# A change to a kernel

A Trainium2 kernel in Tile for eight cores. Each change is traced through the code before it is run; then its result is given, and at the end why.

## The inputs

From the reference program:

~~~python
kernel_name = 'mk_xattn_ffn_d1_seqx_r4_ccf8cf'
~~~

The reference program's inputs, by name, type and shape, before any split over the cores:

~~~text
x: bfloat16 [4, 512, 512]
ctx_1024: bfloat16 [4, 512, 256]
L0_xattn_in_proj_w: bfloat16 [512, 256]
L0_xattn_conv_w: bfloat16 [512, 4]
L0_xattn_conv_b: bfloat16 [512]
L0_xattn_x_proj_w: bfloat16 [48, 512]
L0_xattn_dt_proj_w: bfloat16 [512, 16]
L0_xattn_dt_proj_b: bfloat16 [512]
L0_xattn_A_log: bfloat16 [512, 16]
L0_xattn_D: bfloat16 [512]
L0_ffn_w_gate: bfloat16 [2048, 512]
L0_ffn_w_up: bfloat16 [2048, 512]
L0_ffn_w_down: bfloat16 [512, 2048]
~~~

## The kernel

This version passes the check below. Parts that the changes do not touch are left out, as marked.

~~~python
import concourse.bass as bass
from concourse import mybir
F32 = mybir.dt.float32
BF = mybir.dt.bfloat16
AF = mybir.ActivationFunctionType
ALU = mybir.AluOpType
PSUM = bass.MemoryType.PSUM
P = 128
L = 512
NS = 16
CH = 128
NCH = L // CH
SEG = CH + 2
HN = 8
CHUNKS = [(c * 128, 128) for c in range(4)]
NK = len(CHUNKS)
LAST = NK - 1
TOK = 64
LAT = 180
TICK = 3413.3
T0 = 8408
FILL_FROM = 30000
OFF = {"POOL": 350, "SP": 1000}
PATIENCE = 300
GATE_OFF = -270
GATE_POOL = (0, 1, 2, 3)
SAME = 100
START = {"ACT": 13000, "DVE": 13200, "POOL": 12600, "PE": 13000, "SP": 13000, "DMA": 18000}
BC_T = [13500, 14300, 15600, 17400, 19000]
R_PRIO = [5, 12, 20, 25, 60]
W_PRIO = [-45, 85, -35]
BC_AT = {2: -20, 3: -20}
EXP_OFF = 10
HC_ENG = {(1, 1): 'DVE', (15, 1): 'DVE', (4, 1): 'DVE', (2, 0): 'DVE', (14, 0): 'DVE', (6, 1): 'DVE', (11, 0): 'DVE', (0, 0): 'DVE', (10, 1): 'DVE', (12, 1): 'DVE', (9, 0): 'DVE'}
SPLIT = (0, 1, 2, 5, 8, 9, 11, 13, 14, 15)
BM_POOL = {8: -25, 5: 5, 2: 0, 6: -40, 1: 5, 14: 5}
GT_ENG = {3: 'DVE', 2: 'DVE'}
NPASS = [2, 2, 2, 4]
SILU = (2, 3)
FPRIO = [80, -380, 150, 210]
HEAD = [-180, -60, 120, -640]
class Task:
    def __init__(self, eng, dur, fn, deps, prio, lat, dma, ring, tmin, nolat, seq):
        self.eng, self.dur, self.fn, self.deps, self.prio = eng, dur, fn, deps, prio
        self.lat, self.dma, self.ring, self.tmin, self.nolat, self.seq = lat, dma, ring, tmin, nolat, seq
        self.start = self.done = None
class Ring:
    def __init__(self, n):
        self.n, self.order, self.readers = n, [], {}
    def release(self, task, readers):
        self.readers[task] = readers
    def ready(self):
        if len(self.order) < self.n:
            return 0
        readers = self.readers[self.order[-self.n]]
        if any(r.start is None for r in readers):
            return None
        return max(r.done for r in readers)
class Sched:
    def __init__(self, filler=None):
        self.left, self.n, self.filler, self.cols = [], 0, filler, {}
    def pe_time(self, at, cols, count=True):
        while cols > 0:
            k = int((at + T0) // TICK)
            busy = self.cols.get(k - 1, 0) >= 3060
            rate = 1 / 0.833 if not busy else 1.95 if self.cols.get(k - 2, 0) >= 3060 else 2.4
            room = (k + 1) * TICK - T0 - at
            n = min(cols, max(room * rate, 1))
            if count:
                self.cols[k] = self.cols.get(k, 0) + n
            at += n / rate
            cols -= n
        return int(at) + 1
    def fill(self, at):
        if self.filler is None or at < FILL_FROM:
            return
        while at - self.free["PE"] > 350:
            self.filler()
            self.free["PE"] = self.pe_time(self.free["PE"], 128)
    def ring(self, n):
        return Ring(n)
    def add(self, eng, dur, fn, deps, prio, lat=None, dma=None, ring=None, tmin=0, nolat=()):
        self.n += 1
        t = Task(eng, dur, fn, list(deps), prio, LAT if lat is None else lat, dma, ring, tmin, list(nolat), self.n)
        self.left.append(t)
        return t
    def ready(self, t):
        r = t.tmin
        for d in t.deps:
            if d.start is None:
                return None
            r = max(r, d.done + (0 if d in t.nolat else SAME if d.eng == t.eng and not d.dma else d.lat))
        if t.ring is not None:
            k = t.ring.ready()
            if k is None:
                return None
            r = max(r, k)
        return r
# ... lines 99 to 133 left out
EPS = 1e-5
GROUPS = [list(range(8))]
# ... lines 136 to 149 left out
def kernel(tc, ins, outs):
    nc = tc.nc
    V, S, G, T, SP = nc.vector, nc.scalar, nc.gpsimd, nc.tensor, nc.sync
    out = outs[0]
    from contextlib import ExitStack
    with ExitStack() as es:
        sb = es.enter_context(tc.tile_pool(name="sb", bufs=1))
        w1 = es.enter_context(tc.tile_pool(name="w1", bufs=2))
        pp = es.enter_context(tc.tile_pool(name="pp", bufs=2, space=PSUM))
        py = es.enter_context(tc.tile_pool(name="py", bufs=2, space=PSUM))
        pf = es.enter_context(tc.tile_pool(name="pf", bufs=1, space=PSUM))
        es.enter_context(tc.manual_schedule())
        pr_es = ExitStack()
        pr = pr_es.enter_context(tc.tile_pool(name="pr", bufs=1))
        def t(shape, dt, name):
            return sb.tile(shape, dt, name=name)
        def tp(shape, dt, name):
            return pr.tile(shape, dt, name=name)
        def flat(x):
            return x[:].rearrange("p a b -> p (a b)")
        wgT = t([P, 8, 4 * 256], BF, "wgT")
        wuT = t([P, 8, 4 * 256], BF, "wuT")
        wdT = t([P, 8, 2 * 512], BF, "wdT")
        wgs = t([P, 4, 256], BF, "wgs")
        wus = t([P, 4, 256], BF, "wus")
        wds = t([P, 2, 512], BF, "wds")
        xsend = [t([P, 8, ln // 4], BF, f"xsend{c}") for c, (_, ln) in enumerate(CHUNKS)]
        xrecv = [t([P, 8, ln // 4], BF, f"xrecv{c}") for c, (_, ln) in enumerate(CHUNKS)]
        osend = [t([TOK, 512], BF, f"osend{c}") for c in range(NK)]
        orecv = [t([TOK, 8, 512], BF, f"orecv{c}") for c in range(NK)]
        shared = [wgT[:], wuT[:], wdT[:]] + [a[:] for a in xrecv] + [a[:] for a in orecv]
        ctx_sb = tp([P, 4, 256], BF, "ctx_sb")
        W_sb = tp([P, 4, 256], BF, "W_sb")
        cw_sb = tp([P, 4, 4], BF, "cw_sb")
        cb_sb = tp([P, 4], BF, "cb_sb")
        xp_sb = tp([P, 512], BF, "xp_sb")
        dtw_sb = tp([P, 2, P], BF, "dtw_sb")
        al_sb = tp([P, 2, NS], BF, "al_sb")
        dtb_sb = tp([1, 256], BF, "dtb_sb")
        D_sb = t([P, 2], BF, "D_sb")
        xz = tp([P, 2, L], BF, "xz")
        xc = t([P, 4, 256], BF, "xc")
        wg_sb = tp([P, 2, 512], BF, "wg_sb")
        wu_sb = t([P, 2, 512], BF, "wu_sb")
        wd_sb = t([P, 4, 256], BF, "wd_sb")
        ctx_src = ins["ctx_1024"][0].rearrange("(lb p) d -> p lb d", p=P)
        ones = t([P, P], BF, "ones")
        onesd = t([P, P], BF, "onesd")
        ident = t([P, P], BF, "ident")
        V.memset(ones[:], 1.0)
        G.affine_select(
            out=ident[:], in_=ones[:], compare_op=ALU.is_equal, fill=0.0, base=0,
            pattern=[[-1, P]], channel_multiplier=1,
        )
        G.memset(xp_sb[:], 0.0)
        G.memset(dtw_sb[:], 0.0)
        hx = S.snap(S.partition_id() % 2)
        S.preload_act_table_set("silu_and_others")
        S.dma_start(
            out=xz[:], in_=ins["x"][0][bass.ds(hx * 256, 256), :].rearrange("(et p) l -> p et l", p=P)
        )
        SP.dma_start(out=W_sb[:], in_=ins["L0_xattn_in_proj_w"][:, :].rearrange("(et p) d -> p et d", p=P))
        SP.dma_start(out=cw_sb[:], in_=ins["L0_xattn_conv_w"][:, :].rearrange("(et p) k -> p et k", p=P))
        SP.dma_start(out=ctx_sb[:], in_=ctx_src)
        SP.dma_start(out=xp_sb[0:48, :], in_=ins["L0_xattn_x_proj_w"][:, :])
        SP.dma_start(out=cb_sb[:], in_=ins["L0_xattn_conv_b"][:].rearrange("(et p) -> p et", p=P))
        SP.dma_start(out=dtw_sb[:, :, 0:16], in_=ins["L0_xattn_dt_proj_w"][:, :].rearrange("(et p) r -> p et r", p=P))
        SP.dma_start(out=dtb_sb[:], in_=ins["L0_xattn_dt_proj_b"][:].unsqueeze(0))
        SP.dma_start(out=al_sb[:], in_=ins["L0_xattn_A_log"][:, :].rearrange("(et p) n -> p et n", p=P))
        SP.dma_start(out=wg_sb[:], in_=ins["L0_ffn_w_gate"][:, :].rearrange("(hb p) d -> p hb d", p=P))
        hv = V.snap(V.partition_id() % 2)
        SP.dma_start(out=wu_sb[:], in_=ins["L0_ffn_w_up"][:, :].rearrange("(hb p) d -> p hb d", p=P))
        SP.dma_start(out=wd_sb[:], in_=ins["L0_ffn_w_down"][:, :].rearrange("(db p) h -> p db h", p=P))
        SP.dma_start(out=D_sb[:], in_=ins["L0_xattn_D"][:].rearrange("(et p) -> p et", p=P))
        hs = SP.snap(SP.partition_id() % 2)
        SP.dma_start(
            out=xc[:], in_=ins["x"][0][:, bass.ds(hs * 256, 256)].rearrange("(lb p) e -> p lb e", p=P)
        )
        nsem = 3 + 2 * NK
        cc = es.enter_context(tc.collective(replica_groups=GROUPS, shared_outs=shared, sems=nsem))
        sems = list(cc.sems)
        def bcast(dst, src, sem, **kw):
            inc = cc.remote_dma_broadcast_einops(dst, src, remote_sem=sem, **kw)
            cc.wait_inc(sem, inc, acquire=[dst])
        V.memset(onesd[:], 1.0 / 512.0)
        epst = t([P, 1], F32, "epst")
        V.memset(epst[:], EPS)
        onef = t([P, 1], F32, "onef")
        V.memset(onef[:], 1.0)
        nonesd = t([P, P], BF, "nonesd")
        V.memset(nonesd[:], -1.0 / 512.0)
        xin = tp([P, 4, 3 + L], BF, "xin")
        V.memset(xin[:, :, 0:3], 0.0)
        NAB = 4
        abuf = [t([P, HN, SEG], F32, f"abuf{i}") for i in range(NAB)]
        bbuf = [t([P, HN, SEG], BF, f"bbuf{i}") for i in range(NAB)]
        for i in range(NAB):
            G.memset(abuf[i][:, :, 0:2], 0.0)
            G.memset(bbuf[i][:, :, 0:2], 0.0)
        mhalf = t([P, 2], F32, "mhalf")
        G.memset(mhalf[:], -0.5)
        nb = [0]
        slots = [(pp, "pro"), (pp, "pro"), (py, "y"), (py, "y"), (pf, "g"), (pf, "g"), (pf, "u"), (pf, "o")]
        def bank(shape, dt, at=None):
            pool, tag = slots[nb[0] % 8 if at is None else at]
            nb[0] += at is None
            return pool.tile(shape, dt, name="bk_" + tag, tag=tag, bufs=2 if tag == "g" else None)
        def transposes(blocks, ncols=1024, at=None):
            ps = bank([P, ncols], BF, at)
            for i, blk in enumerate(blocks):
                T.transpose(ps[:, i * P:(i + 1) * P], blk, ident[:])
            return ps
        ctxT = tp([P, 2, L], BF, "ctxT")
        WT = tp([P, 2, 512], BF, "WT")
        diagw = tp([P, 4, 4, P], BF, "diagw")
        xpT = tp([P, 4, P], BF, "xpT")
        dtT = tp([P, 256], BF, "dtT")
        u = tp([P, 4, L], BF, "u")
        xdbl = t([P, L], BF, "xdbl")
        delta = t([P, 2, L], F32, "delta")
        du = t([P, 2, L], BF, "du")
        uown = t([P, 2, L], BF, "uown")
        Bbc = t([P, 3, NS, CH], BF, "Bbc")
        Cbc = t([P, 3, NS, CH], BF, "Cbc")
        bc_dram = nc.dram_tensor("bc_dram", [NCH, 32, CH], BF)
        LA, LR = 128, 384
        aA = t([P, 2, LA], F32, "aA")
        aR = t([P, 2, LR], F32, "aR")
        wps = bank([P, P], F32)
        for i in range(26):
            T.matmul(wps[:], ones[:], ones[:], start=True, stop=True)
        def taps(eng, et):
            for k in range(4):
                eng.tensor_scalar(diagw[:, et, k, :], ident[:], cw_sb[:, et, k:k + 1], None, ALU.mult)
        taps(G, 3)
        taps(V, 0)
        for e2 in range(2):
            ps = transposes([W_sb[:, et, db * P:(db + 1) * P] for db in range(2) for et in (2 * e2, 2 * e2 + 1)], 512)
            dst, src = WT[:, :, e2 * 256:e2 * 256 + 256], ps[:].rearrange("p (a b) -> p a b", a=2)
            if e2 == 0:
                S.copy(dst, src)
            else:
                V.tensor_copy(dst, src)
        for lh in range(2):
            ps = transposes([ctx_sb[:, lb, db * P:(db + 1) * P] for db in range(2) for lb in range(2 * lh, 2 * lh + 2)], 512)
            dst, src = ctxT[:, :, lh * 256:lh * 256 + 256], ps[:].rearrange("p (a b) -> p a b", a=2)
            S.copy(dst, src)
        taps(V, 1)
        taps(V, 2)
        cb_f = t([P, 4], F32, "cb_f")
        V.tensor_copy(cb_f[:], cb_sb[:])
        aexp = t([P, 2, NS], F32, "aexp")
        Aneg = t([P, 2, NS], F32, "Aneg")
        def inproj_a():
            ps = bank([P, 4, LA], F32)
            for et in range(4):
                for db in range(2):
                    T.matmul(ps[:, et, :], WT[:, db, et * P:(et + 1) * P], ctxT[:, db, 0:LA], start=db == 0, stop=db == 1)
            S.copy(xin[:, 0:2, 3:3 + LA], ps[:, 0:2, :])
            V.tensor_copy(xin[:, 2:4, 3:3 + LA], ps[:, 2:4, :])
        def inproj_r(et):
            ps = bank([P, LR], F32)
            for db in range(2):
                T.matmul(ps[:], WT[:, db, et * P:(et + 1) * P], ctxT[:, db, LA:L], start=db == 0, stop=db == 1)
            if et % 2 == 0:
                S.copy(xin[:, et, 3 + LA:3 + L], ps[:])
            else:
                V.tensor_copy(xin[:, et, 3 + LA:3 + L], ps[:])
        def conv_a():
            ps = bank([P, 4, LA], F32)
            for et in range(4):
                for k in range(4):
                    T.matmul(ps[:, et, :], diagw[:, et, k, :], xin[:, et, k:k + LA], start=k == 0, stop=k == 3)
            for et in range(4):
                S.activation(u[:, et, 0:LA], ps[:, et, :], AF.Silu, bias=cb_f[:, et:et + 1])
        def conv_r(et):
            ps = bank([P, LR], F32)
            for k in range(4):
                T.matmul(ps[:], diagw[:, et, k, :], xin[:, et, LA + k:L + k], start=k == 0, stop=k == 3)
            S.activation(u[:, et, LA:L], ps[:], AF.Silu, bias=cb_f[:, et:et + 1])
        def xproj(l0, l1):
            ps = bank([P, l1 - l0], F32)
            for et in range(4):
                T.matmul(ps[:], xpT[:, et, :], u[:, et, l0:l1], start=et == 0, stop=et == 3)
            V.tensor_copy(xdbl[:, l0:l1], ps[:])
        def dtproj(ps, et, l0, l1):
            n = (l1 - l0) // P
            T.matmul(ps, dtT[:, et * P:(et + 1) * P], xdbl[:, l0:l1], start=True, stop=False)
            T.matmul(
                ps.rearrange("p (a b) -> p a b", a=n), dtb_sb[:, et * P:(et + 1) * P],
                ones[0:1, :].unsqueeze(1).to_broadcast([1, n, P]), start=False, stop=True,
            )
        def own(l0, l1):
            V.tensor_copy(uown[:, :, l0:l1], u[:, bass.ds(hv * 2, 2), l0:l1])
        def bounce(c):
            SP.dma_start(out=bc_dram[c, :, :], in_=xdbl[16:48, c * CH:(c + 1) * CH])
        def load_bc(c, which, n0=0, n1=NS):
            buf, k = (Cbc, NS) if which else (Bbc, 0)
            SP.dma_start(out=buf[:, c % 3, n0:n1, :], in_=bc_dram[c, k + n0:k + n1, :].partition_broadcast(P))
        def sp_min(a, ps):
            V.tensor_scalar(a, ps, 30.0, None, ALU.min)
        def sp_exp(a):
            S.activation(a, a, AF.Exp)
        def sp_ln(a):
            S.activation(a, a, AF.Ln, bias=onef[:, 0:1])
        def sp_end(d, ps, a):
            V.tensor_tensor(d, ps, a, ALU.max)
        def mkdu(l0, l1, eng):
            eng.tensor_tensor(du[:, :, l0:l1], delta[:, :, l0:l1], uown[:, :, l0:l1], ALU.mult)
        st = t([P, 2, 6], F32, "st")
        mv = t([P, 2, 2], F32, "mv")
        ve = t([P, 2], F32, "ve")
        rstd = t([P, 2], F32, "rstd")
        nbias = t([P, 2], F32, "nbias")
        sz = t([P, 2, L], BF, "sz")
        inproj_a()
        inproj_r(0)
        inproj_r(1)
        ps = transposes([xp_sb[:, et * P:(et + 1) * P] for et in range(4)], 512)
        V.tensor_copy(flat(xpT), ps[:])
        ps = transposes([dtw_sb[:, et, :] for et in range(2)], 256)
        V.tensor_copy(dtT[:], ps[:])
        conv_a()
        V.bn_stats(st[:, 0, :], xz[:, 0, :])
        inproj_r(2)
        inproj_r(3)
        conv_r(0)
        xproj(0, LA)
        bounce(0)
        load_bc(0, 0, 0, 8)
        load_bc(0, 0, 8, 16)
        load_bc(0, 1)
        conv_r(1)
        dtA = bank([P, 2, LA], F32)
        for et in range(2):
            dtproj(dtA[:, et, :], et, 0, LA)
        V.bn_stats(st[:, 1, :], xz[:, 1, :])
        sp_min(aA[:], dtA[:])
        for et in range(2):
            V.bn_aggr(mv[:, et, :], st[:, et, :])
        V.tensor_scalar(ve[:], mv[:, :, 1], EPS, None, ALU.add)
        G.tensor_tensor(rstd[:], ve[:], mhalf[:, 0:2], ALU.pow)
        own(0, LA)
        V.scalar_tensor_tensor(nbias[:], mv[:, :, 0], -1.0, rstd[:], ALU.mult, ALU.mult)
        conv_r(2)
        conv_r(3)
        for et in range(2):
            S.activation(sz[:, et, :], xz[:, et, :], AF.Silu, scale=rstd[:, et:et + 1], bias=nbias[:, et:et + 1])
        S.preload_act_table_set("natural_log_exp_and_others")
        xproj(LA, L)
        own(LA, L)
        bounce(1)
        load_bc(1, 0)
        load_bc(1, 1)
        dtR = [bank([P, LR], F32, at=6 + et) for et in range(2)]
        for et in range(2):
            dtproj(dtR[et][:], et, LA, L)
        ps = transposes([wg_sb[:, hb, db * P:(db + 1) * P] for db in range(4) for hb in range(2)])
        V.tensor_copy(flat(wgs), ps[:])
        S.activation(aexp[:], al_sb[:], AF.Exp)
        G.tensor_scalar(Aneg[:], aexp[:], -1.0, None, ALU.mult)
        sp_exp(aA[:])
        sp_ln(aA[:])
        sp_end(delta[:, :, 0:LA], dtA[:], aA[:])
        mkdu(0, LA, V)
        slots_ = [(c, et, hf * HN, HN) for c in range(NCH) for et in range(2) for hf in range(2)]
        def abv(g):
            return abuf[g % NAB][:], bbuf[g % NAB][:]
        def exps(j, lo=0, hi=HN):
            c, et, hf = j // 4, (j % 4) // 2, j % 2
            for n in range(lo, hi):
                nn = hf * HN + n
                src = delta[:, et, c * CH:(c + 1) * CH]
                dst = abuf[j % NAB][:, n, 2:]
                S.activation(dst, src, AF.Exp, scale=Aneg[:, et, nn:nn + 1])
        def bcv(buf, g):
            c, et, n0, nn = slots_[g]
            l0, ln = CHUNKS[c]
            return buf[:, (l0 // CH) % 3, n0:n0 + nn, l0 % CH:l0 % CH + ln]
        def bmul(g, eng, half=None):
            c, et, n0, nn = slots_[g]
            l0, ln = CHUNKS[c]
            lo, hi = (0, nn) if half is None else (half * nn // 2, (half + 1) * nn // 2)
            eng.tensor_tensor(
                abv(g)[1][:, lo:hi, 2:], du[:, et, l0:l0 + ln].unsqueeze(1).to_broadcast([P, hi - lo, ln]), bcv(Bbc, g)[:, lo:hi, :], ALU.mult,
            )
        xT = t([P, 2, L], BF, "xT")
        xd2 = t([P, 2, CH], BF, "xd2")
        diagD = t([P, 2, P], BF, "diagD")
        wgv = wgT[:].rearrange("p r (d h) -> p r d h", d=4)
        wuv = wuT[:].rearrange("p r (d h) -> p r d h", d=4)
        wdv = wdT[:].rearrange("p r (h d) -> p r h d", h=2)
        def mk_diagD():
            for et in range(2):
                V.tensor_scalar(diagD[:, et, :], ident[:], D_sb[:, et:et + 1], None, ALU.mult)
        pr_es.close()
        wk = es.enter_context(tc.tile_pool(name="wk", bufs=2, reuse_waits="tile"))
        def centred(c):
            r = xrecv[c]
            tk = CHUNKS[c][1] // 8
            def rt(i):
                return r[:].rearrange("p (b i) t -> p b i t", i=2).rearrange("p b h (e t) -> p b (h e) t", e=2)[:, :, i, :]
            xcp = pp.tile([P, 4, 4, tk], F32, name="xcp", tag="pro")
            T.matmul(xcp[:], ident[:], flat(r), start=True, stop=False)
            for j in range(4):
                T.matmul(xcp[:], nonesd[:], rt(j).unsqueeze(2).to_broadcast([P, 4, 4, tk]), start=False, stop=j == 3)
            return xcp
        def flat3(x):
            return x[:].rearrange("p a b c -> p (a b c)")
        def squares(xcp, tk):
            sq = wk.tile([P, 4, 4 * tk], BF, name="sq", tag="sq")
            S.activation(sq[:].rearrange("p d (b t) -> p b d t", b=4), xcp[:], AF.Square)
            xcn = wk.tile([P, 4, 4, tk], BF, name="xcn", tag="xcn")
            S.copy(flat3(xcn), flat3(xcp))
            return sq, xcn
        def scaled(xcn, rb, tk):
            xn = wk.tile([P, 4, 4, tk], BF, name="xn", tag="xn")
            V.tensor_tensor(xn[:], xcn[:], rb.rearrange("p (b t) -> p b t", b=4).unsqueeze(2).to_broadcast([P, 4, 4, tk]), ALU.mult)
            return xn
        def proj(ps, wv, xn, blocks):
            for i, H in enumerate(blocks):
                for d in range(4):
                    T.matmul(ps[:, i, :], wv[:, H // 2, d, (H % 2) * P:(H % 2 + 1) * P], xn[:, :, d, :], start=d == 0, stop=d == 3)
        def down(o, gt, tok, blocks, last):
            for i, H in enumerate(blocks):
                for d in range(4):
                    T.matmul(
                        o[:, :, d, :], wdv[:, H // 2, H % 2, d * P:(d + 1) * P], gt[:, i * tok:(i + 1) * tok],
                        start=False, stop=last and d == 3 and i == len(blocks) - 1,
                    )
        def residual(o, c):
            T.matmul(o[:], ident[:], flat(xrecv[c]), start=True, stop=False)
        def gather(c):
            bcast(orecv[c][:], osend[c][:], sems[3 + NK + c], repeat="R p f -> S p R f")
        def store(c):
            l0, ln = CHUNKS[c]
            tk = ln // 8
            SP.dma_start(
                out=out[:, l0:l0 + ln, :].rearrange("b (t R) d -> b t (R d)", R=8),
                in_=orecv[c][:].rearrange("p R d -> p (R d)"),
            )
        ybank = py.tile([P, 4, CH], F32, name="ybank", tag="y")
        fbank = py.tile([P, 512], F32, name="fbank", tag="y")
        sch = Sched(lambda: T.matmul(fbank[:, 0:P], ones[:], ident[:], start=True, stop=True))
        add = sch.add
        hcs, ys, hh, st_ = {}, {}, {}, {}
        ring_h, ring_hc, ring_y, ring_pp = sch.ring(3), sch.ring(3), sch.ring(4), sch.ring(2)
        ring_g, ring_u, ring_o = sch.ring(2), sch.ring(1), sch.ring(1)
        rings_wk = {}
        def wring(tag, n=2):
            return rings_wk.setdefault(tag, sch.ring(n))
        NB = len(slots_)
        def pe_transposes(key, blocks, at):
            def fn():
                st_[key] = transposes(blocks, at=at)
            return fn
        t_wu0 = add("PE", 870, pe_transposes("wu", [wu_sb[:, hb, db * P:(db + 1) * P] for db in range(4) for hb in range(2)], 4), [], -30)
        t_wd0 = add("PE", 870, pe_transposes("wd", [wd_sb[:, db, hb * P:(hb + 1) * P] for hb in range(2) for db in range(4)], 5), [], -29)
        t_xt0 = add("PE", 870, pe_transposes("xT", [xc[:, lb, et * P:(et + 1) * P] for et in range(2) for lb in range(4)], 0), [], -28)
        t_wu1 = add("ACT", 947, lambda: S.copy(flat(wus), st_["wu"][:]), [t_wu0], W_PRIO[0])
        t_wd1 = add("ACT", 947, lambda: S.copy(flat(wds), st_["wd"][:]), [t_wd0], W_PRIO[1])
        t_xT = add("ACT", 947, lambda: S.copy(
            flat(xT).rearrange("p (c s t) -> p c s t", s=8, t=16), st_["xT"][:].rearrange("p (c t s) -> p c s t", s=8, t=16),
        ), [t_xt0], W_PRIO[2])
        t_dD = add("DVE", 326, mk_diagD, [], 2)
        t_ab = [add("DVE", 468, lambda et=et: sp_min(aR[:, et, :], dtR[et][:]), [], R_PRIO[0]) for et in range(2)]
        t_se = add("ACT", 692, lambda: sp_exp(aR[:]), t_ab, R_PRIO[1])
        t_sl = add("ACT", 692, lambda: sp_ln(aR[:]), [t_se], R_PRIO[1])
        t_dl = [add("DVE", 470, lambda et=et: sp_end(delta[:, et, LA:L], dtR[et][:], aR[:, et, :]), [t_sl], R_PRIO[2]) for et in range(2)]
        t_du = add("POOL", 1640, lambda: mkdu(LA, L, G), t_dl, R_PRIO[3])
        t_tanh = add("ACT", 1283, lambda: S.preload_act_table_set("exp_and_others"), [t_sl], R_PRIO[4])
        t_exp, t_bm, t_scan, t_hc, t_carry, t_acc, t_gate = {}, {}, {}, {}, {}, {}, {}
        t_bc = {0: ([], []), 1: ([], [])}
        prio = lambda g, d=0: 10 * g + d
        def mk_wg2():
            a = add("POOL", 60, lambda: bcast(wgT[:], flat(wgs), sems[0], repeat="R p f -> S p R f"), [t_hc[1][0]], -20, dma=5825, lat=330)
            b = add("POOL", 60, lambda: bcast(wuT[:], flat(wus), sems[1], repeat="R p f -> S p R f"), [t_wu1, a], -20, dma=5825, lat=330, nolat=[a])
            return a, b
        def mk_wd2():
            return add("POOL", 60, lambda: bcast(wdT[:], flat(wds), sems[2], repeat="R p f -> S p R f"), [t_wd1, t_a2a[0]], -20, dma=5825, lat=330)
        def mk_late(c):
            free = [t_wu2] if c == 2 else [t_wd2]
            a = add("POOL", 230, lambda: G.tensor_copy(xd2[:, c % 2, :], xdbl[:, c * CH:(c + 1) * CH]), free, prio(BC_AT[c]), tmin=0)
            b = add("SP", 360, lambda: SP.dma_start(out=bc_dram[c, :, :], in_=xd2[16:48, c % 2, :]), [a], prio(BC_AT[c]), dma=46, lat=550)
            return b
        def mk_late2(c, b, bdeps, cdeps):
            tb = add("SP", 360, lambda: load_bc(c, 0), [b] + bdeps, prio(BC_AT[c], 1), dma=1589, lat=1000)
            tc_ = add("SP", 360, lambda: load_bc(c, 1), [b] + cdeps, prio(BC_AT[c], 2), dma=1589, lat=1000)
            t_bc[c] = ([tb], [tc_])
        def do_scan(g, lo, hi):
            a, b = abv(g)
            if lo == 0:
                hh[g] = wk.tile([P, HN, SEG], BF, name="h", tag="h", bufs=3)
            V.tensor_tensor_scan(
                hh[g][:, lo:hi, :].rearrange("p n s -> p (n s)"), a[:, lo:hi, :].rearrange("p n s -> p (n s)"),
                b[:, lo:hi, :].rearrange("p n s -> p (n s)"), 0.0, ALU.mult, ALU.add,
            )
        def do_hc(g, part, eng):
            c, et, n0, nn = slots_[g]
            if part == 0:
                hcs[g] = wk.tile([P, nn, CHUNKS[c][1]], BF, name="hc", tag="hc", bufs=3)
            lo, hi = part * nn // 2, (part + 1) * nn // 2
            eng.tensor_tensor(hcs[g][:, lo:hi, :], hh[g][:, lo:hi, 2:], bcv(Cbc, g)[:, lo:hi, :], ALU.mult)
        def do_carry(g):
            c, et, n0, nn = slots_[g]
            ln = CHUNKS[c][1]
            h = hh[g]
            G.tensor_copy(bbuf[g % NAB][:, :, 1], h[:, :, ln + 1])
        def do_acc(g, part):
            c, et, n0, nn = slots_[g]
            l0, ln = CHUNKS[c]
            if n0 == 0 and part == 0:
                ys[c, et] = ybank[:, (2 * c + et) % 4, 0:ln]
                T.matmul(ys[c, et], diagD[:, et, :], uown[:, et, l0:l0 + ln], start=True, stop=False)
            lo, hi = part * nn // 2, (part + 1) * nn // 2
            for n in range(lo, hi):
                T.matmul(ys[c, et], ident[:], hcs[g][:, n, :], start=False, stop=n0 + n == NS - 1)
        def do_gate1(c, et):
            l0, ln = CHUNKS[c]
            gt = st_["gt", c, et] = wk.tile([P, ln], BF, name="gt", tag="gt")
            V.tensor_tensor(
                gt[:].rearrange("p (s t) -> p s t", s=8), ys[c, et].rearrange("p (t s) -> p s t", s=8),
                sz[:, et, l0:l0 + ln].rearrange("p (t s) -> p s t", s=8), ALU.mult,
            )
        def do_gate2(c, et, eng=V):
            l0, ln = CHUNKS[c]
            eng.tensor_tensor(
                xsend[c][:].rearrange("p s (e t) -> p s e t", e=2)[:, :, et, :],
                st_["gt", c, et][:].rearrange("p (s t) -> p s t", s=8),
                xT[:, et, l0:l0 + ln].rearrange("p (s t) -> p s t", s=8), ALU.add,
            )
        lsrc = {}
        t_a2a = {}
        for g in range(NB):
            c, et, n0, nn = slots_[g]
            l0, ln = CHUNKS[c]
            ch = l0 // CH
            if g == 2:
                t_wg2, t_wu2 = mk_wg2()
            if g == 4:
                t_wd2 = mk_wd2()
            if g in (8, 12):
                b = mk_late(ch)
                old = [x for x in range(4)] if ch == 3 else []
                mk_late2(ch, b, [y for x in old for y in t_bm[x]], [y for x in old for y in t_hc[x]])
            dep = [t_scan[g - 4][-1]] + t_dl if g >= 4 else []
            ed = t_exp[g] = [add("ACT", 586, lambda g=g, k=k: exps(g, 2 * k, 2 * k + 2), dep, prio(g, EXP_OFF)) for k in range(4)]
            bd = ([t_scan[g - 4][-1]] if g >= 4 else []) + t_bc[ch][0]
            bd += [t_du] if g >= 4 else []
            tb0 = BC_T[g % 2] if g < 4 else BC_T[3] if g < 8 else 0
            if g in BM_POOL:
                b1 = add("POOL", 1107, lambda g=g: bmul(g, G, 0), bd, prio(g, BM_POOL[g]), tmin=tb0)
                t_bm[g] = [b1, add("POOL", 1107, lambda g=g: bmul(g, G, 1), bd + [b1], prio(g, BM_POOL[g]), tmin=tb0, nolat=[b1])]
            else:
                t_bm[g] = [add("DVE", 602, lambda g=g: bmul(g, V), bd, prio(g, -12), tmin=tb0)]
            cr = [t_carry[g - 4]] if g >= 4 else []
            ns = 2 if g in SPLIT else 1
            t_scan[g] = []
            for k in range(ns):
                lo, hi = k * HN // ns, (k + 1) * HN // ns
                t_scan[g].append(add(
                    "DVE", 49 + int((hi - lo) * SEG / .48), lambda g=g, lo=lo, hi=hi: do_scan(g, lo, hi),
                    ed[lo // 2:hi // 2] + t_bm[g] + cr + (t_scan[g][-1:]), prio(g), ring=ring_h if k == 0 else None, nolat=t_scan[g][-1:],
                ))
            t_hc[g] = []
            for part in range(2):
                e = HC_ENG.get((g, part), "POOL")
                t_hc[g].append(add(
                    e, 1107 if e == "POOL" else 335, lambda g=g, part=part, e=e: do_hc(g, part, G if e == "POOL" else V),
                    [t_scan[g][0 if part == 0 else -1]] + t_bc[ch][1] + ([t_hc[g][0]] if part else []), prio(g, 3), ring=ring_hc if part == 0 else None,
                    tmin=BC_T[2] if g < 4 else BC_T[4] if g < 8 else 0, nolat=[t_hc[g][0]] if part else [],
                ))
            rel = list(t_hc[g])
            if g < 12:
                t_carry[g] = add("POOL", 151, lambda g=g: do_carry(g), [t_scan[g][-1]], prio(g, 1))
                rel.append(t_carry[g])
            ring_h.release(t_scan[g][0], rel)
            first = n0 == 0
            for part in range(2):
                d = [t_hc[g][part]] + ([t_dD] + t_acc.get(g - 1, []) if first and part == 0 else [t_acc[g][0]] if part else t_acc[g - 1])
                t_acc.setdefault(g, []).append(add(
                    "PE", int(.833 * ln * (nn // 2 + (first and part == 0))), lambda g=g, part=part: do_acc(g, part), d, prio(g, -200),
                    ring=ring_y if first and part == 0 else None,
                ))
                if first and part == 0:
                    ystart = t_acc[g][0]
            ring_hc.release(t_hc[g][0], t_acc[g])
            if n0 + nn == NS:
                if c in GATE_POOL:
# ... lines 639 to 649 left out
                        "POOL", 60, lambda c=c: bcast(xrecv[c][:], xsend[c][:], sems[3 + c], rearrange="R p S f -> S p R f"),
# ... lines 651 to 653 left out
        W_RDY = [t_wu2, t_wd2]
        t_out = []
        def build_ffn(c, pr0):
# ... lines 657 to 661 left out
            W = nblk * tok
            s = {}
            cnt = [0]
            def p(head=False):
                cnt[0] += 1
                return (pr0 if not head else HEAD[c]) + cnt[0] * .01
            def wt(key, shape, dt=BF, tag=None, bufs=None):
                s[key] = wk.tile(shape, dt, name=tag or key, tag=tag or key, **({"bufs": bufs} if bufs else {}))
                return s[key]
            pdma = [t_a2a[c]]
            def f_xcp():
                s["xcp"] = centred(c)
            a_xcp = add("PE", int(.833 * 1280 * f), f_xcp, pdma, p(True), ring=ring_pp)
            def f_sq():
                S.activation(wt("sq", [P, 4, tok])[:].rearrange("p d (b t) -> p b d t", b=4), s["xcp"][:], AF.Square)
            a_sq = add("ACT", int(264 * f), f_sq, [a_xcp], p(True), ring=wring("sq"))
            def f_xcn():
                S.copy(flat3(wt("xcn", [P, 4, 4, tk])), flat3(s["xcp"]))
            a_xcn = add("ACT", int(264 * f), f_xcn, [a_xcp], p(True), ring=wring("xcn"))
            ring_pp.release(a_xcp, [a_sq, a_xcn])
            def f_var():
                s["var"] = pp.tile([P, tok], F32, name="var", tag="pro")
                for i in range(4):
                    T.matmul(s["var"][0:tok, 0:1], s["sq"][:, i, :], onesd[:, 0:1], start=i == 0, stop=i == 3)
            a_var = add("PE", 120, f_var, [a_sq], p(True), ring=ring_pp)
            wring("sq").release(a_sq, [a_var])
            def f_vee():
                S.activation(wt("vee", [tok, 1], F32)[:], s["var"][0:tok, 0:1], AF.Identity, bias=epst[0:tok, 0:1])
            a_vee = add("ACT", 145, f_vee, [a_var], p(True), ring=wring("vee"))
            ring_pp.release(a_var, [a_vee])
            def f_rs():
                G.tensor_tensor(wt("dg", [tok, 1])[:], s["vee"][:], mhalf[0:tok, 0:1], ALU.pow)
            a_dg = add("POOL", 505, f_rs, [a_vee], p(True), ring=wring("dg"))
            wring("vee").release(a_vee, [a_dg])
            def f_rb():
                s["rb"] = pp.tile([P, tok], F32, name="rb", tag="pro")
                T.matmul(s["rb"][:], s["dg"][:, 0:1].to_broadcast([tok, P]), ident[0:tok, 0:tok], start=True, stop=True)
            a_rb = add("PE", 60, f_rb, [a_dg], p(True), ring=ring_pp)
            wring("dg").release(a_dg, [a_rb])
            def f_xn():
                s["xn"] = scaled(s["xcn"], s["rb"][:], tk)
# ... lines 703 to 705 left out
            def f_proj(kind, q, part):
                half = nblk // 2
                if part == 0:
                    if kind == "g":
                        s[kind, q] = pf.tile([P, nblk, tok], F32, name="g", tag="g", bufs=2)[:]
                    elif npass == 4 and q % 2:
                        s[kind, q] = ybank[:, q // 2 * 2:q // 2 * 2 + 2, :].rearrange("p a (b k) -> p (a b) k", k=tok)
                    else:
                        s[kind, q] = pf.tile([P, nblk, tok], F32, name="up", tag="u")[:]
                for i in range(part * half, part * half + half):
                    H = q * nblk + i
# ... lines 717 to 721 left out
            def fl(x):
                return x.rearrange("p a b -> p (a b)")
            def f_th(q):
                S.activation(wt(("th", q), [P, W], tag="fth")[:], fl(s["g", q]), AF.Tanh, scale=0.5)
            def f_uc(q):
                S.activation(wt(("uc", q), [P, W], tag="uc")[:], fl(s["u", q]), AF.Copy, scale=0.5)
            def f_sg(q):
                V.scalar_tensor_tensor(wt(("sg", q), [P, W], tag="sg")[:], s["th", q][:], 1.0, fl(s["g", q]), ALU.add, ALU.mult)
            def f_gt(q, e):
                e.tensor_tensor(wt(("gated", q), [P, W], tag="gated")[:], s["sg", q][:], s["uc", q][:], ALU.mult)
            def f_silu(q):
                S.activation(wt(("sg", q), [P, W], tag="sg")[:], fl(s["g", q]), AF.Silu)
            def f_gu(q):
                V.tensor_tensor(wt(("gated", q), [P, W], tag="gated")[:], s["sg", q][:], fl(s["u", q]), ALU.mult)
# ... lines 736 to 768 left out
            def f_down(q, part):
                if q == 0 and part == 0:
                    s["o"] = pf.tile([P, 4, 4, tk], F32, name="o", tag="o")
                    residual(s["o"], c)
                half = nblk // 2
                for i in range(part * half, part * half + half):
                    H = q * nblk + i
                    for d in range(4):
                        T.matmul(
                            s["o"][:, :, d, :], wdv[:, H // 2, H % 2, d * P:(d + 1) * P], s["gated", q][:, i * tok:(i + 1) * tok],
                            start=False, stop=H == 15 and d == 3,
                        )
# ... lines 781 to 793 left out
            def f_x3():
                wt("x3", [P, 4, tok])
                S.copy(s["x3"][:].rearrange("p d (b t) -> p d b t", b=4), s["o"][:].rearrange("p b d t -> p d b t"))
            a_x3 = add("ACT", 264, f_x3, [prev], p(), ring=wring("x3"))
            ring_o.release(o_first, [a_x3])
            def f_tr():
                s["tr"] = pp.tile([P, 512], BF, name="tr", tag="pro")
                for d in range(4):
                    T.transpose(s["tr"][0:tok, d * P:(d + 1) * P], s["x3"][:, d, :], ident[:])
# ... lines 803 to 812 left out
~~~

## The check

Each version is built for the chip and then run in the instruction-level simulator with its race detector on. The run must end, and the outputs must be finite and agree with the reference within bounds. A version can fail by a data race, a semaphore race, a deadlock, NaN or inf, wrong values, a read of memory that it has not written, or a refusal by the build. The simulator fills memory that was never written with NaN and refuses most reads of bytes that still belong to an earlier tile. Tile gives a tile its slot at its first write; tiles of one tag take their slots in the order in which the code first writes them, while other ready work may be reordered; a deadlock over slots is found when the kernel is built.

## Change 1, to the kernel above

~~~diff
--- before.py
+++ after.py
@@ -25,10 +25,11 @@
 GATE_OFF = -270
 GATE_POOL = (0, 1, 2, 3)
 SAME = 100
-START = {"ACT": 13000, "DVE": 13200, "POOL": 12600, "PE": 13000, "SP": 13000, "DMA": 18000}
+START = {"ACT": 14200, "DVE": 13500, "POOL": 12600, "PE": 13000, "SP": 13000, "DMA": 18000}
 BC_T = [13500, 14300, 15600, 17400, 19000]
 R_PRIO = [5, 12, 20, 25, 60]
-W_PRIO = [-45, 85, -35]
+W_PRIO = [-41, 85, -39, -42]
+W_ENG = ["DVE", "ACT", "DVE", "DVE"]
 BC_AT = {2: -20, 3: -20}
 EXP_OFF = 10
 HC_ENG = {(1, 1): 'DVE', (15, 1): 'DVE', (4, 1): 'DVE', (2, 0): 'DVE', (14, 0): 'DVE', (6, 1): 'DVE', (11, 0): 'DVE', (0, 0): 'DVE', (10, 1): 'DVE', (12, 1): 'DVE', (9, 0): 'DVE'}
@@ -185,14 +186,14 @@
         xp_sb = tp([P, 512], BF, "xp_sb")
         dtw_sb = tp([P, 2, P], BF, "dtw_sb")
         al_sb = tp([P, 2, NS], BF, "al_sb")
-        dtb_sb = tp([1, 256], BF, "dtb_sb")
         D_sb = t([P, 2], BF, "D_sb")
         xz = tp([P, 2, L], BF, "xz")
         xc = t([P, 4, 256], BF, "xc")
-        wg_sb = tp([P, 2, 512], BF, "wg_sb")
+        wg_sb = t([P, 2, 512], BF, "wg_sb")
         wu_sb = t([P, 2, 512], BF, "wu_sb")
         wd_sb = t([P, 4, 256], BF, "wd_sb")
         ctx_src = ins["ctx_1024"][0].rearrange("(lb p) d -> p lb d", p=P)
+        xdbl = t([P, L], BF, "xdbl")
         ones = t([P, P], BF, "ones")
         onesd = t([P, P], BF, "onesd")
         ident = t([P, P], BF, "ident")
@@ -214,7 +215,7 @@
         SP.dma_start(out=xp_sb[0:48, :], in_=ins["L0_xattn_x_proj_w"][:, :])
         SP.dma_start(out=cb_sb[:], in_=ins["L0_xattn_conv_b"][:].rearrange("(et p) -> p et", p=P))
         SP.dma_start(out=dtw_sb[:, :, 0:16], in_=ins["L0_xattn_dt_proj_w"][:, :].rearrange("(et p) r -> p et r", p=P))
-        SP.dma_start(out=dtb_sb[:], in_=ins["L0_xattn_dt_proj_b"][:].unsqueeze(0))
+        SP.dma_start(out=dtw_sb[:, :, 96], in_=ins["L0_xattn_dt_proj_b"][:].rearrange("(et p) -> p et", p=P))
         SP.dma_start(out=al_sb[:], in_=ins["L0_xattn_A_log"][:, :].rearrange("(et p) n -> p et n", p=P))
         SP.dma_start(out=wg_sb[:], in_=ins["L0_ffn_w_gate"][:, :].rearrange("(hb p) d -> p hb d", p=P))
         hv = V.snap(V.partition_id() % 2)
@@ -234,6 +235,8 @@
         V.memset(onesd[:], 1.0 / 512.0)
         epst = t([P, 1], F32, "epst")
         V.memset(epst[:], EPS)
+        V.memset(xdbl[32:96, :], 0.0)
+        V.memset(xdbl[96:128, :], 1.0)
         onef = t([P, 1], F32, "onef")
         V.memset(onef[:], 1.0)
         nonesd = t([P, P], BF, "nonesd")
@@ -265,7 +268,6 @@
         xpT = tp([P, 4, P], BF, "xpT")
         dtT = tp([P, 256], BF, "dtT")
         u = tp([P, 4, L], BF, "u")
-        xdbl = t([P, L], BF, "xdbl")
         delta = t([P, 2, L], F32, "delta")
         du = t([P, 2, L], BF, "du")
         uown = t([P, 2, L], BF, "uown")
@@ -300,13 +302,13 @@
         V.tensor_copy(cb_f[:], cb_sb[:])
         aexp = t([P, 2, NS], F32, "aexp")
         Aneg = t([P, 2, NS], F32, "Aneg")
-        def inproj_a():
-            ps = bank([P, 4, LA], F32)
-            for et in range(4):
+        def inproj_a(e2):
+            ps = bank([P, 2, LA], F32)
+            for e in range(2):
+                et = 2 * e2 + e
                 for db in range(2):
-                    T.matmul(ps[:, et, :], WT[:, db, et * P:(et + 1) * P], ctxT[:, db, 0:LA], start=db == 0, stop=db == 1)
-            S.copy(xin[:, 0:2, 3:3 + LA], ps[:, 0:2, :])
-            V.tensor_copy(xin[:, 2:4, 3:3 + LA], ps[:, 2:4, :])
+                    T.matmul(ps[:, e, :], WT[:, db, et * P:(et + 1) * P], ctxT[:, db, 0:LA], start=db == 0, stop=db == 1)
+            (V.tensor_copy if e2 else S.copy)(xin[:, 2 * e2:2 * e2 + 2, 3:3 + LA], ps[:])
         def inproj_r(et):
             ps = bank([P, LR], F32)
             for db in range(2):
@@ -315,13 +317,15 @@
                 S.copy(xin[:, et, 3 + LA:3 + L], ps[:])
             else:
                 V.tensor_copy(xin[:, et, 3 + LA:3 + L], ps[:])
-        def conv_a():
-            ps = bank([P, 4, LA], F32)
-            for et in range(4):
+        def conv_a(e2):
+            ps = bank([P, 2, LA], F32)
+            for e in range(2):
+                et = 2 * e2 + e
                 for k in range(4):
-                    T.matmul(ps[:, et, :], diagw[:, et, k, :], xin[:, et, k:k + LA], start=k == 0, stop=k == 3)
-            for et in range(4):
-                S.activation(u[:, et, 0:LA], ps[:, et, :], AF.Silu, bias=cb_f[:, et:et + 1])
+                    T.matmul(ps[:, e, :], diagw[:, et, k, :], xin[:, et, k:k + LA], start=k == 0, stop=k == 3)
+            for e in range(2):
+                et = 2 * e2 + e
+                S.activation(u[:, et, 0:LA], ps[:, e, :], AF.Silu, bias=cb_f[:, et:et + 1])
         def conv_r(et):
             ps = bank([P, LR], F32)
             for k in range(4):
@@ -331,14 +335,9 @@
             ps = bank([P, l1 - l0], F32)
             for et in range(4):
                 T.matmul(ps[:], xpT[:, et, :], u[:, et, l0:l1], start=et == 0, stop=et == 3)
-            V.tensor_copy(xdbl[:, l0:l1], ps[:])
+            V.tensor_copy(xdbl[0:48, l0:l1], ps[0:48, :])
         def dtproj(ps, et, l0, l1):
-            n = (l1 - l0) // P
-            T.matmul(ps, dtT[:, et * P:(et + 1) * P], xdbl[:, l0:l1], start=True, stop=False)
-            T.matmul(
-                ps.rearrange("p (a b) -> p a b", a=n), dtb_sb[:, et * P:(et + 1) * P],
-                ones[0:1, :].unsqueeze(1).to_broadcast([1, n, P]), start=False, stop=True,
-            )
+            T.matmul(ps, dtT[:, et * P:(et + 1) * P], xdbl[:, l0:l1], start=True, stop=True)
         def own(l0, l1):
             V.tensor_copy(uown[:, :, l0:l1], u[:, bass.ds(hv * 2, 2), l0:l1])
         def bounce(c):
@@ -362,56 +361,54 @@
         rstd = t([P, 2], F32, "rstd")
         nbias = t([P, 2], F32, "nbias")
         sz = t([P, 2, L], BF, "sz")
-        inproj_a()
+        def zgate(et):
+            S.activation(sz[:, et, :], xz[:, et, :], AF.Silu, scale=rstd[:, et:et + 1], bias=nbias[:, et:et + 1])
+        inproj_a(0)
+        inproj_a(1)
         inproj_r(0)
         inproj_r(1)
         ps = transposes([xp_sb[:, et * P:(et + 1) * P] for et in range(4)], 512)
         V.tensor_copy(flat(xpT), ps[:])
         ps = transposes([dtw_sb[:, et, :] for et in range(2)], 256)
         V.tensor_copy(dtT[:], ps[:])
-        conv_a()
-        V.bn_stats(st[:, 0, :], xz[:, 0, :])
+        conv_a(0)
+        conv_a(1)
+        for et in range(2):
+            V.bn_stats(st[:, et, :], xz[:, et, :])
         inproj_r(2)
         inproj_r(3)
+        for et in range(2):
+            V.bn_aggr(mv[:, et, :], st[:, et, :])
+        V.tensor_scalar(ve[:], mv[:, :, 1], EPS, None, ALU.add)
+        G.tensor_tensor(rstd[:], ve[:], mhalf[:, 0:2], ALU.pow)
         conv_r(0)
         xproj(0, LA)
+        V.scalar_tensor_tensor(nbias[:], mv[:, :, 0], -1.0, rstd[:], ALU.mult, ALU.mult)
         bounce(0)
         load_bc(0, 0, 0, 8)
         load_bc(0, 0, 8, 16)
         load_bc(0, 1)
+        zgate(0)
         conv_r(1)
-        dtA = bank([P, 2, LA], F32)
+        dtA = bank([P, 2, LA], F32, at=6)
         for et in range(2):
             dtproj(dtA[:, et, :], et, 0, LA)
-        V.bn_stats(st[:, 1, :], xz[:, 1, :])
         sp_min(aA[:], dtA[:])
-        for et in range(2):
-            V.bn_aggr(mv[:, et, :], st[:, et, :])
-        V.tensor_scalar(ve[:], mv[:, :, 1], EPS, None, ALU.add)
-        G.tensor_tensor(rstd[:], ve[:], mhalf[:, 0:2], ALU.pow)
         own(0, LA)
-        V.scalar_tensor_tensor(nbias[:], mv[:, :, 0], -1.0, rstd[:], ALU.mult, ALU.mult)
+        zgate(1)
         conv_r(2)
         conv_r(3)
-        for et in range(2):
-            S.activation(sz[:, et, :], xz[:, et, :], AF.Silu, scale=rstd[:, et:et + 1], bias=nbias[:, et:et + 1])
         S.preload_act_table_set("natural_log_exp_and_others")
+        S.activation(aexp[:], al_sb[:], AF.Exp)
         xproj(LA, L)
         own(LA, L)
         bounce(1)
         load_bc(1, 0)
         load_bc(1, 1)
-        dtR = [bank([P, LR], F32, at=6 + et) for et in range(2)]
+        dtR = [bank([P, LR], F32, at=2 + et) for et in range(2)]
         for et in range(2):
             dtproj(dtR[et][:], et, LA, L)
-        ps = transposes([wg_sb[:, hb, db * P:(db + 1) * P] for db in range(4) for hb in range(2)])
-        V.tensor_copy(flat(wgs), ps[:])
-        S.activation(aexp[:], al_sb[:], AF.Exp)
         G.tensor_scalar(Aneg[:], aexp[:], -1.0, None, ALU.mult)
-        sp_exp(aA[:])
-        sp_ln(aA[:])
-        sp_end(delta[:, :, 0:LA], dtA[:], aA[:])
-        mkdu(0, LA, V)
         slots_ = [(c, et, hf * HN, HN) for c in range(NCH) for et in range(2) for hf in range(2)]
         def abv(g):
             return abuf[g % NAB][:], bbuf[g % NAB][:]
@@ -503,15 +500,31 @@
             def fn():
                 st_[key] = transposes(blocks, at=at)
             return fn
-        t_wu0 = add("PE", 870, pe_transposes("wu", [wu_sb[:, hb, db * P:(db + 1) * P] for db in range(4) for hb in range(2)], 4), [], -30)
-        t_wd0 = add("PE", 870, pe_transposes("wd", [wd_sb[:, db, hb * P:(hb + 1) * P] for hb in range(2) for db in range(4)], 5), [], -29)
-        t_xt0 = add("PE", 870, pe_transposes("xT", [xc[:, lb, et * P:(et + 1) * P] for et in range(2) for lb in range(4)], 0), [], -28)
-        t_wu1 = add("ACT", 947, lambda: S.copy(flat(wus), st_["wu"][:]), [t_wu0], W_PRIO[0])
-        t_wd1 = add("ACT", 947, lambda: S.copy(flat(wds), st_["wd"][:]), [t_wd0], W_PRIO[1])
-        t_xT = add("ACT", 947, lambda: S.copy(
-            flat(xT).rearrange("p (c s t) -> p c s t", s=8, t=16), st_["xT"][:].rearrange("p (c t s) -> p c s t", s=8, t=16),
-        ), [t_xt0], W_PRIO[2])
+        def move(eng, dst, src):
+            (S.copy if eng == "ACT" else V.tensor_copy)(dst, src)
+        def moved(key, i, fn):
+            e = W_ENG[i]
+            return add(e, 947 if e == "ACT" else 598, lambda: fn(e), [t_tr[key]], W_PRIO[i])
+        t_tr = {
+            "wg": add("PE", 870, pe_transposes("wg", [wg_sb[:, hb, db * P:(db + 1) * P] for db in range(4) for hb in range(2)], 4), [], -31),
+            "wu": add("PE", 870, pe_transposes("wu", [wu_sb[:, hb, db * P:(db + 1) * P] for db in range(4) for hb in range(2)], 5), [], -30),
+            "xT": add("PE", 870, pe_transposes("xT", [xc[:, lb, et * P:(et + 1) * P] for et in range(2) for lb in range(4)], 0), [], -28),
+            "wd": add("PE", 870, pe_transposes("wd", [wd_sb[:, db, hb * P:(hb + 1) * P] for hb in range(2) for db in range(4)], 1), [], -29),
+        }
+        t_wg1 = moved("wg", 3, lambda e: move(e, flat(wgs), st_["wg"][:]))
+        t_wu1 = moved("wu", 0, lambda e: move(e, flat(wus), st_["wu"][:]))
+        t_wd1 = moved("wd", 1, lambda e: move(e, flat(wds), st_["wd"][:]))
+        t_xT = moved("xT", 2, lambda e: move(
+            e, flat(xT).rearrange("p (c s t) -> p c s t", s=8, t=16), st_["xT"][:].rearrange("p (c t s) -> p c s t", s=8, t=16),
+        ))
         t_dD = add("DVE", 326, mk_diagD, [], 2)
+        t_d0 = []
+        for et in range(2):
+            a = add("ACT", 165, lambda et=et: sp_exp(aA[:, et, :]), [], -300)
+            a = add("ACT", 190, lambda et=et: sp_ln(aA[:, et, :]), [a], -300)
+            b = add("DVE", 201, lambda et=et: sp_end(delta[:, et, 0:LA], dtA[:, et, :], aA[:, et, :]), [a], -300)
+            a = add("DVE", 201, lambda et=et: V.tensor_tensor(du[:, et, 0:LA], delta[:, et, 0:LA], uown[:, et, 0:LA], ALU.mult), [b], -299)
+            t_d0.append((b, a))
         t_ab = [add("DVE", 468, lambda et=et: sp_min(aR[:, et, :], dtR[et][:]), [], R_PRIO[0]) for et in range(2)]
         t_se = add("ACT", 692, lambda: sp_exp(aR[:]), t_ab, R_PRIO[1])
         t_sl = add("ACT", 692, lambda: sp_ln(aR[:]), [t_se], R_PRIO[1])
@@ -522,7 +535,7 @@
         t_bc = {0: ([], []), 1: ([], [])}
         prio = lambda g, d=0: 10 * g + d
         def mk_wg2():
-            a = add("POOL", 60, lambda: bcast(wgT[:], flat(wgs), sems[0], repeat="R p f -> S p R f"), [t_hc[1][0]], -20, dma=5825, lat=330)
+            a = add("POOL", 60, lambda: bcast(wgT[:], flat(wgs), sems[0], repeat="R p f -> S p R f"), [t_hc[1][0], t_wg1], -20, dma=5825, lat=330)
             b = add("POOL", 60, lambda: bcast(wuT[:], flat(wus), sems[1], repeat="R p f -> S p R f"), [t_wu1, a], -20, dma=5825, lat=330, nolat=[a])
             return a, b
         def mk_wd2():
@@ -592,10 +605,10 @@
                 b = mk_late(ch)
                 old = [x for x in range(4)] if ch == 3 else []
                 mk_late2(ch, b, [y for x in old for y in t_bm[x]], [y for x in old for y in t_hc[x]])
-            dep = [t_scan[g - 4][-1]] + t_dl if g >= 4 else []
+            dep = [t_scan[g - 4][-1]] + t_dl if g >= 4 else [t_d0[et][0]]
             ed = t_exp[g] = [add("ACT", 586, lambda g=g, k=k: exps(g, 2 * k, 2 * k + 2), dep, prio(g, EXP_OFF)) for k in range(4)]
             bd = ([t_scan[g - 4][-1]] if g >= 4 else []) + t_bc[ch][0]
-            bd += [t_du] if g >= 4 else []
+            bd = bd + ([t_du] if g >= 4 else [t_d0[et][1]])
             tb0 = BC_T[g % 2] if g < 4 else BC_T[3] if g < 8 else 0
             if g in BM_POOL:
                 b1 = add("POOL", 1107, lambda g=g: bmul(g, G, 0), bd, prio(g, BM_POOL[g]), tmin=tb0)
~~~

### Trace

1. The diff, hunk by hunk.
- START, W_PRIO and W_ENG: queue model times, priorities, and engines for four PSUM moves.
- `dtb_sb` goes; `wg_sb` moves from `pr` to `sb`; `xdbl` is allocated earlier.
- The bias DMA now lands in `dtw_sb[:, :, 96]`.
- Two memsets: `xdbl[32:96]` to 0 and `xdbl[96:128]` to 1.
- `inproj_a` and `conv_a` are split by `e2`, each half in its own bank.
- `xproj` copies only partitions 0:48; `dtproj` is one matmul.
- The prologue is reordered; `dtA` sits at slot 6 and `dtR` at slots 2 and 3.
- The `wg` transposes, the `wgs` move and the chunk 0 softplus and `du` become scheduled tasks (`t_tr`, `t_wg1`, `t_d0`). Dependencies are added to `mk_wg2`, `t_exp` and `bd`.

2. Bias by matmul. `dtw_sb` is zeroed by `G.memset`, then columns 0:16 and column 96 are filled by DMA on disjoint bytes. After the transpose, `dtT` rows 0:16 hold weights, row 96 holds the bias, and all others hold 0. `xdbl` row 96 holds 1.0. Rows 97:128 of ones meet zero weights, and rows 16:48 (B and C values) meet zero weights. The product is therefore weights times dt plus bias, as before. Both `dtT` halves take it, since the DMA maps "(et p) -> p et".

3. Are all rows of `xdbl` written before the matmul reads all 128? The memsets give 32:128 over all 512 columns, and `xproj` gives 0:48. Rows 32:48 are written twice on VectorE, memset first in the code, and the overlap is tracked. `bounce` reads 16:48 and gets real values. `mk_late` copies all 128 rows, every one defined.

4. Are the new partition ranges legal? `xdbl[32:96]` starts at a quadrant boundary and spans 64 partitions, and `xdbl[96:128]` spans 32. The Trainium skill gives no limit on a span starting at 32, so this operand stays a residual risk of refusal. The copy from `ps[0:48, :]` starts at 0.

5. Bank counter. `wps` 0; WT 1, 2; ctxT 3, 4; `inproj_a` 5, 6; `inproj_r(0)` 7; `inproj_r(1)` 0; xpT 1; dtT 2; `conv_a` 3, 4; `inproj_r(2)` 5; `inproj_r(3)` 6; `conv_r(0)` 7; `xproj` 0; `conv_r(1)` 1; `dtA` 6; `conv_r(2)` 2; `conv_r(3)` 3; `xproj` 4; `dtR` 2, 3. Each earlier occupant has its evacuation copy in the code before the next tile of that slot. `dtA` stays live in "u" until the `t_d0` maxima, and the next "u" tile comes with the FFN.

6. Accumulation flags. `dtA` holds two groups in one bank, one after the other, each with `start=True, stop=True`. PSUM Partial Sum Buffer in the Trainium skill says a first matmul clears bits, not data, so the finished group survives. `conv_a` and `inproj_a` run each group to its end before the next starts.

7. Tag "y" now carries `dtR[0]`, `dtR[1]`, `ybank`, `fbank`. Can `ybank` be first written while both `dtR` are still to be read? `t_dl` is the last reader, behind `t_ab`, `t_se` and `t_sl`. `t_acc[0][0]` has no dependency on `t_dl`, so nothing in the task graph orders them. By the model: ACT starts at 14200, the four short `t_d0` steps end near 14900, and `t_se` must wait for both `t_ab` on VectorE. `exps(0)` (priority 10) holds ACT to about 17600, and `t_ab` (priority 5) yields VectorE to scan 0 (priority 0) and `hc(0,0)` (priority 3). So `t_dl` is ready only after both.

8. The other side: the first half of scan 0 ends near 18600, the second near 19800, and `hc(0,0)` on VectorE ends near 20100. So `t_acc[0][0]` starts near 20300, before `t_dl[0]`. This is an estimate, since the body of `run` is left out. If the matmul were traced first, would the engines form a cycle? The PE write would wait for `t_dl` on VectorE. `t_dl` needs `t_sl` on ACT, which needs `t_ab`; none of these tasks needs a `t_acc`. The first task that does is the `hc` ring reuse three groups later. No wait cycle follows from the dependencies, though a fixed-order slot allocator could object.

9. `fbank` is first written by the filler, only after `FILL_FROM = 30000`, well past both `dtR` reads.

10. Tag "pro": `xT` takes slot 0 and `wd` slot 1, after `xproj` and `conv_r(1)` tiles already copied. `ring_pp` does not know of `wd`. `xcp` of chunk 0 waits for `t_a2a[0]`, after groups 0 to 3 and an exchange. `t_wd1` has priority 85, is ready near 16700, and needs only an ACT gap. `xcp` can take the `xT` slot meanwhile. Since `t_wd1` depends only on PE transposes, no cycle appears. Tag "g" has `wg` and `wu`, moved early at -42 and -41; `W_RDY` names `t_wu2` and `t_wd2`, and `t_wu2` follows the `wgT` broadcast.

11. `pr_es.close()` lies before the scheduled tasks. Those read `wg_sb`, now in `sb`, and `aA`, `uown`, `sz`, also in `sb`. `al_sb`, `xz`, `u` and `dtT` are read before the close. No read of a released `pr` tile remains.

12. Chunk 0 ordering. `t_exp` for g under 4 depends on `t_d0[et][0]`, so the `delta` half is traced first. `bd` takes `t_d0[et][1]`, so `du` precedes `bmul`. `mk_wg2` adds `t_wg1`, so `wgs` is written before the broadcast. `Aneg` is written in the prologue. `nbias` is computed after the Pool `rstd` and before `zgate(0)`.

13. Activation sets. Silu work ends with `conv_r(3)`; both `zgate` calls come before the preload. `t_tanh` follows `t_sl`, while the `t_d0` logarithms at -300 run before it.

14. New operands: the `xT` move on VectorE has one PSUM source and an SBUF destination, and `sp_end` has one PSUM input. Space: `sb` rises by 2048 bytes to about 174 KB and `pr` holds about 26 KB, which fits under 208 KiB.

15. No certain fault appears. The riskiest access is `ybank` in a bank that `dtR` held, closed by `t_dl` depending only on `[t_sl]`, none of whose ancestors waits for the accumulation. The 64-row memset at partition 32 comes next. The forecast is a pass.

Verdict before the run: it passes the check (chance of passing: 68 in 100).

### Result

The version was refused by the build.

~~~text
AssertionError: Memset output 0 (xdbl_149) accesses 64 partitions starting at partition 32; an SBUF/PSUM operand of a non-DMA instruction must start at partition 0 (up to 128 partitions), 64 (up to 64) or 32 or 96 (up to 32)
~~~

## Trying a fix

Step 4 named this operand as a residual risk: `V.memset(xdbl[32:96, :], 0.0)` covers 64 partitions from 32, where the message allows 32. Starting at 0, up to 128 are allowed, so `xdbl[0:96, :]` repairs it; `xproj` later overwrites 0:48. The other new ranges, 96:128 and 0:48, are legal.

~~~diff
--- before.py
+++ after.py
@@ -236,5 +236,5 @@
         epst = t([P, 1], F32, "epst")
         V.memset(epst[:], EPS)
-        V.memset(xdbl[32:96, :], 0.0)
+        V.memset(xdbl[0:96, :], 0.0)
         V.memset(xdbl[96:128, :], 1.0)
         onef = t([P, 1], F32, "onef")
~~~

The memset becomes 96 partitions from 0, which the message permits. Rows 48:96 stay zero, row 96 stays one, and rows 0:48 are overwritten by `xproj` later on the same engine. No bytes are added. The refusal may have hidden a second fault: `ybank` takes a "y" slot of `dtR`, and nothing in the task graph puts `t_dl` before `t_acc[0][0]`. That missing order is the main remaining doubt. Chance of passing: 77 in 100.

The patched version passed the check.

The run confirms the cure: with the memset widened to 96 partitions from 0, the version builds and passes; it was not run on a chip. Rows 0:32 are now also zeroed before `xproj` overwrites them, and no part of the change is given up. The pass includes `ybank` after `dtR` in tag "y", so the forecast's doubt did not come true. Which order the modelled times give depends on the left-out `run`.

## Why change 1 failed

The case is decided by the rule in the message: the partition count of a non-DMA operand is bounded according to its start. The rule is taken from the message alone. Before the change no memset touched `xdbl`: `xproj` copied all 128 partitions from 0, which is within the bound. `bounce` reads `xdbl[16:48]` by DMA, to which the message's rule does not apply.

On a chip. The build refuses this version, so no program exists and nothing reaches a chip.

The trace in hindsight. Step 4 reached the deciding operand and quoted its span, "starts at a quadrant boundary and spans 64 partitions", but left it as "a residual risk of refusal". The count allowed from that start was not settled, and step 15 ranked it below the `ybank` question. The patched version keeps `dtR` at slots 2 and 3 and passes, so the sharing of tag "y" was no fault there.

Steps 7 and 8 rest on times estimated from the printed durations and priorities; the body of `run`, which decides the order, is not printed. Step 8's claim that the first task needing a `t_acc` is the `hc` ring reuse three groups later is false: `t_acc[0][1]` already takes `[t_acc[g][0]]`, and the first part of group 1 takes `t_acc[g - 1]`, though these are TensorE tasks.

Step 5 says that every earlier occupant of a slot has an evacuation copy; `wps` has none, since its warm-up results are never read. Step 10's time for `t_wd1`, near 16700, does not follow from the printed priorities: if the lower number goes first, `wd` at -29 is transposed before `xT` at -28, so it ends near 13000 + 3 * 870 = 15610 and its copy is ready near 15790. Step 13's "Silu work ends with `conv_r(3)`" holds for the prologue only: `f_silu` in the FFN also runs `AF.Silu`, and the lines that schedule it are left out.

To carry over. When a change adds a compute instruction on a partition slice, check the count against the start as well as the start itself: by the message, 32 or 96 allows 32 partitions, 64 allows 64, and only 0 allows 128.
